# A change to a kernel

A Trainium2 kernel in raw Bass for eight cores. Each change is traced through the code before it is run; then its result is given, and at the end why.

## The inputs

From the reference program:

~~~python
kernel_name = 'mk_seq_postln_d1_jaxref_1024_2b0b7f'
~~~

The reference program's inputs, by name, type and shape, before any split over the cores:

~~~text
L0_attn_x: float32 [4, 4096, 1024]
L0_attn_W_in: float32 [1024, 3072]
L0_attn_b_in: float32 [3072]
L0_attn_k0: float32 [1, 1024, 128]
L0_attn_k1: float32 [1, 1024, 128]
L0_attn_gamma: float32 [1024]
L0_attn_beta: float32 [1024]
L0_attn_W_out: float32 [1024, 1024]
L0_attn_b_out: float32 [1024]
L0_ffn_norm1_w: float32 [1024]
L0_ffn_w1: float32 [4096, 1024]
L0_ffn_act_scale: float32 [1]
L0_ffn_act_bias: float32 [1]
L0_ffn_norm2_w: float32 [4096]
L0_ffn_w2: float32 [1024, 4096]
~~~

## The kernel

This version passes the check below. Parts that the changes do not touch are left out, as marked.

~~~python
import numpy as np
import ml_dtypes
import concourse.bass as bass
import concourse.mybir as mybir
from concourse.bass_utils import run_bass_kernel_spmd
F32 = mybir.dt.float32
BF16 = mybir.dt.bfloat16
F16 = mybir.dt.float16
F8 = mybir.dt.float8e4
OP = mybir.AluOpType
ACT = mybir.ActivationFunctionType
AX = mybir.AxisListType.X
BFnp = ml_dtypes.bfloat16
D = 1024
OPROJ = 3072
HID = 4096
KS = 128
TILE = 128
NHALO = 2
NT = 16
NALL = NHALO + NT
NWELEM = float(HID * D)
# ... lines 23 to 26 left out
    S = np.asarray(sgn, np.float64).copy()
    quarter = (P % 64 == 0)
    v0 = np.select([P == 0, P == 64, P == 128, P == 192], [0.0, 1.0, 0.0, -1.0])
    S = np.where(quarter, S * v0, S)
    P = np.where(quarter, 64, P)
    return P.astype(np.float32), S.astype(np.float32)
def _host_consts():
# ... lines 34 to 38 left out
        P, S = _phase_pair(phase, np.broadcast_to(np.asarray(sgn, np.float64),
                                                  P0.shape))
# ... lines 41 to 51 left out
    fr = np.arange(128)[:, None]
    j = np.arange(128, 256)[None, :]
    ph1 = fr * j + 64
    sg1 = np.where(fr == 0, 1.0 / N, 2.0 / N) * np.ones_like(j, dtype=np.float64)
    put("winv1", ph1, sg1)
    put("nwinv1", ph1, -sg1)
    ph2 = fr * j
# ... lines 59 to 62 left out
    kk = np.arange(KS)[:, None]
    put("mc", kk * f + 64, 1.0)
    phi = kk * f
# ... lines 66 to 68 left out
    phb = kk * f + 64
    phb[:, 0:1] = 128 * kk + 64
# ... lines 71 to 73 left out
    c["ones_sq"] = np.ones((128, 128), np.float32)
    return c
_CONST_SPECS = (("trig_p", [128, 1280], BF16), ("trig_s", [128, 1280], BF16),
                ("ones_sq", [128, 128], F32))
_ENGS = ("tensor", "vector", "scalar", "gpsimd", "sync")
_DMA_LANES = {"DS": 12, "DQ": 12}
_SEMS = (("T", "V", "S", "Q")
         + tuple(f"DS{i}" for i in range(_DMA_LANES["DS"]))
         + tuple(f"DQ{i}" for i in range(_DMA_LANES["DQ"])))
_INC = {"tensor": "T", "vector": "V", "scalar": "S", "gpsimd": "Q"}
class Sch:
# ... lines 85 to 89 left out
    def _flat(toks):
        out = []
        def rec(d):
            if not d:
                return
            if isinstance(d, tuple) and len(d) == 2 and isinstance(d[0], str):
                out.append(d)
# ... lines 97 to 99 left out
        rec(tuple(toks))
        return tuple(out)
    def op(self, eng, fn, after=(), inc=True):
        sem = _INC[eng] if inc else None
        if sem:
            self.cnt[sem] += 1
        self.ops[eng].append((fn, self._flat(after), sem, 1))
        return (sem, self.cnt[sem]) if sem else None
    def dma(self, eng, out, in_, after=(), **kw):
        q = "DQ" if eng == "gpsimd" else "DS"
        sem = f"{q}{self.lane[q]}"
        self.lane[q] = (self.lane[q] + 1) % _DMA_LANES[q]
        after = self._flat(after)
        if self.cnt[sem] > 0:
            after = after + ((sem, self.cnt[sem]),)
        self.cnt[sem] += 16
        self.ops[eng].append((lambda e: e.dma_start(out=out, in_=in_, **kw), after, sem, 16))
        return (sem, self.cnt[sem])
    def everything(self):
        return tuple((s, v) for s, v in self.cnt.items() if v > 0)
    def replay(self, eng_name, e, sems):
        waited = {}
        for fn, after, sem, by in self.ops[eng_name]:
            need = {}
            for s, v in after:
# ... lines 125 to 149 left out
def build_nc():
# ... lines 151 to 156 left out
    x_halo = din("x_halo", [NHALO * TILE, D])
    hm = din("hm", [128, NHALO])
    W_in = din("W_in", [D, OPROJ])
    b_in = din("b_in", [1, OPROJ])
# ... lines 161 to 163 left out
    W_out = din("W_out", [D, D])
    b_out = din("b_out", [1, D])
    nw1_r = din("nw1_r", [1, D])
    w1_t = din("w1_t", [D, HID])
    as_i = din("as_i", [1, 1])
    ab_i = din("ab_i", [1, 1])
    nw2_r = din("nw2_r", [1, HID])
    w2_t = din("w2_t", [HID, D])
# ... lines 172 to 177 left out
    ones_sq = A("ones_sq", [128, 128], F32)
    trig = A("trig", [128, 7 * 128], BF16)
    hm_s = A("hm_s", [128, NHALO], F32)
# ... lines 181 to 184 left out
    ln = {p: A("ln" + p, [128, 5 * NALL], F32) for p in "12"}
    xp_t = [A("xp0", [128, D], BF16)]
    stat = A("stat", [128, 8 * NT], F32)
    ch = A("ch", [128, 8 * 2 * NT], F32)
    mv3 = A("mv3", [128, 5 * NT], F32)
# ... lines 190 to 192 left out
    stg = [A(f"stg{i}", [128, 1024], F32) for i in range(3)]
    stg7 = A("stg7", [128, 1024], F32)
    o_wq1 = ar.cur
    wq1 = A("wq1", [128, 8 * HID], F8)
# ... lines 197 to 200 left out
    Wo = A("Wo", [128, 8 * D], BF16)
    o_K = ar.cur
    Ktab = [[A(f"K{k}{n}", [128, D], BF16) for n in "CIB"] for k in range(2)]
# ... lines 204 to 207 left out
    xr = [A(f"xr{i}", [128, D], F32) for i in range(4)]
    o_xn = ar.cur
    xn = [A(f"xn{i}", [128, D], BF16) for i in range(2)]
# ... lines 211 to 221 left out
    xpo = A("xpo", [128, D], BF16)
# ... lines 223 to 225 left out
    stg += [A(f"stg{i}", [128, 1024], F32) for i in range(3, 7)] + [stg7]
# ... lines 227 to 231 left out
    gamma_s = A("gamma_s", [128, 8], F32)
    beta_s = A("beta_s", [128, 8], F32)
    assert ar.cur <= o_x2 + D * 2
    ar.cur = o_free
    wq2b = A("wq2b", [128, 16 * D], F8)
    ar.cur = o_free + 8 * D
    t1 = [A("t1_0", [128, D], F32)]
    sqj = [A("sqj0", [128, D], BF16)]
    q16 = [A("q16_0", [128, D], F16)]
    assert ar.cur == o_free + 8 * D * 2
    t1.append(A("t1_1", [128, D], F32))
    sqj.append(A("sqj1", [128, D], BF16))
    q16 += [A(f"q16_{i}", [128, D], F16) for i in (1, 2)]
    xp_t += [A(f"xp{i}", [128, D], BF16) for i in (1, 2)]
    xq2o = [A("xq2o0", [128, D], BF16)]
    assert ar.cur == o_free + 16 * D * 2
    nw2r = A("nw2r", [128, HID], BF16)
    xq2o.append(A("xq2o1", [128, D], BF16))
    xq1T1 = A("xq1T1", [128, D], BF16)
    assert ar.cur <= o_free + 24 * D * 2
    ar.cur = o_K
    t2f = {2: A("t2f2", [128, D], F32)}
    ar.cur = o_K + 3 * D * 2
    t2f[3] = A("t2f3", [128, D], F32)
    ar.cur = o_beff
    t2f[0], t2f[1] = (A(f"t2f{i}", [128, D], F32) for i in range(2))
    ar.cur = o_xr + 2 * D * 4
    r1s = [A(f"r1s{i}", [128, D], F32) for i in range(2)]
    ar.cur = o_xn
    xq1 = A("xq1", [128, D], BF16)
    xq1T = [A("xq1T0", [128, D], BF16), xq1T1]
    nw1r = A("nw1r", [128, D], BF16)
    ar.cur = o_v
    xq2T = [A(f"xq2T{i}", [128, D], BF16) for i in range(4)]
    assert ar.cur == o_y1
    out_t = A("outb", [128, D], F32)
    sch = Sch()
    op, dma = sch.op, sch.dma
    from contextlib import ExitStack
    ctx = ExitStack()
    ps = [ctx.enter_context(nc.psum_tensor(f"ps{i}", [128, 1024], F32)) for i in range(4)]
    sems = {s: ctx.enter_context(nc.semaphore("sem_" + s)) for s in _SEMS}
    free = {}
    F = free.get
    turn = [0, 1, 2, 3]
    def rot():
        i = turn.pop(0)
        turn.append(i)
        return i, F(f"ps{i}")
    def half(i, h):
        return ps[i][:, h * 512:(h + 1) * 512]
    def act(out, in_, func, after=(), **kw):
        return op("scalar", lambda e: e.activation(out, in_, func, **kw), after)
    def tt(out, a, b, o, after=()):
        return op("vector", lambda e: e.tensor_tensor(out, a, b, o), after)
    def ts(out, a, s1, s2, o0, o1=None, after=()):
        if o1 is None:
            return op("vector", lambda e: e.tensor_scalar(out, a, s1, None, o0), after)
        return op("vector", lambda e: e.tensor_scalar(out, a, s1, s2, o0, o1), after)
    def stt(out, a, s, b, o0, o1, after=()):
        return op("vector", lambda e: e.scalar_tensor_tensor(out, a, s, b, o0, o1), after)
    def table(sid, after=()):
        op("scalar", lambda e: e.add_instruction(mybir.InstLoadActFuncSet(
# ... lines 295 to 308 stand in the diff
        tok_c = op("vector", (lambda i, val: lambda e: e.memset(cc[:, i:i + 1], val))(i, val))
    eps5, eps8, nmagic = (cc[:, i:i + 1] for i in range(3))
    def xsrc(j):
        return x_halo[j * TILE:(j + 1) * TILE, :] if j < NHALO else \
            x_own[(j - NHALO) * TILE:(j - NHALO + 1) * TILE, :]
    tok_x, tok_ln1, tok_xn, tok_xnT, tok_xadd = {}, {}, {}, {}, {}
    tok_v, tok_x1, tok_x2, tok_y1, tok_y2, tok_y2T = {}, {}, {}, {}, {}, {}
    tok_r, tok_ln2, tok_st, out_ps = {}, {}, {}, {}
    def xload(j):
        tok_x[j] = dma("sync", xr[j % 4][:], xsrc(j), (F(f"xr{j % 4}"),))
    tok_tp = dma("sync", tg[0][:], dram["c_trig_p"])
    tok_ts = dma("sync", tg[1][:], dram["c_trig_s"])
    tok_bt = dma("sync", beta_s[:], beta_t)
    tok_gm = dma("sync", gamma_s[:], gamma_t)
    tok_kT = [dma("sync", stg[3 + k_][:], kT_d[k_]) for k_ in range(2)]
# ... lines 324 to 330 stand in the diff
        g, c = divmod(p, 8)
        tok_wst[p] = dma("gpsimd", wst[p % 8][:],
                         W_in[c * 128:(c + 1) * 128, g * D:(g + 1) * D], after)
    for p in range(8):
        wst_load(p)
    _tp = 2.0 * np.pi
    _chi = float(np.float32(_tp / 256.0))
    _clo = float(np.float32(_tp / 256.0 - np.float64(_chi)))
    _thi = float(np.float32(_tp))
    _tlo = float(np.float32(_tp - np.float64(_thi)))
    tok_trig = {}
    def trig_sin():
        tP, tA, tB, tC = (tg[i][:] for i in (0, 2, 3, 4))
        k = ts(tA, tP, _chi, None, OP.mult, after=(tok_tp,))
        k = stt(tB, tP, _clo, tA, OP.mult, OP.add, (k,))
# ... lines 346 to 354 stand in the diff
        tok_trig["f"] = tt(trig[:], tg[4][:, 0:896], tg[1][:, 0:896], OP.mult)
# ... lines 356 to 381 stand in the diff
                         (tok_xn[j], F(f"xnT{j % 3}")), transpose=True)
# ... lines 383 to 389 stand in the diff
            wst_load(p + 8, (tok_cast[p], tok_acc[p]))
    def cast(p):
        g, c = divmod(p, 8)
        tok_cast[p] = tok_wg[g] = act(
            Wg[g][:, c * D:(c + 1) * D], wst[p % 8][:], ACT.Identity,
            (tok_wst[p], tok_gm, F("tg") if g else None), scale=gamma_s[:, c:c + 1])
        refill(p)
# ... lines 397 to 427 stand in the diff
        i, fr = rot()
        mm = None
        for h in range(2):
# ... lines 431 to 437 stand in the diff
        i, fr = rot()
        mm = None
        for h in range(2):
            for c in range(8):
                mm = op("tensor", (lambda h, c: lambda e: e.matmul(
                    half(i, h), xnT[j % 3][:, c * 128:(c + 1) * 128],
                    Wg[g][:, c * D + h * 512:c * D + (h + 1) * 512],
                    start=(c == 0), stop=(c == 7)))(h, c),
                    (tok_xnT[j], tok_wg[g], fr) if h == 0 and c == 0 else (),
                    inc=(h == 1 and c == 7))
# ... lines 448 to 457 stand in the diff
        if j < NHALO:
            t = ts(dst[:], dst[:], hm_s[:, j:j + 1], None, OP.mult, after=(t, tok_hm))
        tok_v[j] = t
    def proj_gate(j, g):
        i, mm = project(j, g)
        dst = (x1_b, x2_b)[g - 1]
        t = tt(dst[:], ps[i][:], beff[g][:], OP.add, (mm, tok_beff[g], F(f"x{g}")))
        free[f"ps{i}"] = t
        (tok_x1, tok_x2)[g - 1][j] = t
        if j == NALL - 1:
            seam(g, mm, t)
    def conv_fwd(k_, prev, cur, tp, tc):
        banks = []
        for a, b in (("wf1a", "wf1b"), ("wf2a", "wf2b")):
            i, fr = rot()
            mm = None
            for h in range(2):
                s = slice(h * 512, (h + 1) * 512)
                op("tensor", (lambda a, i, h, s: lambda e: e.matmul(
                    half(i, h), wf[a], prev[:, s], start=True, stop=False))(a, i, h, s),
                    (fr, tp, tok_trig["f"]), inc=False)
                mm = op("tensor", (lambda b, i, h, s: lambda e: e.matmul(
                    half(i, h), wf[b], cur[:, s], start=False, stop=True))(b, i, h, s),
                    (tc,), inc=(h == 1))
            banks.append((i, mm))
        return banks
    def conv_prod(k_, banks):
        toks = []
        for n, (re, tab) in enumerate(((0, 0), (0, 1), (1, 1), (1, 2))):
            i, mm = banks[re]
            toks.append(tt(Pb[n][:], ps[i][:], Ktab[k_][tab][:], OP.mult,
                           (mm, tok_K[k_], F(f"Pb{n}"))))
            free[f"ps{i}"] = toks[-1]
        free[f"K{k_}"] = toks[-1]
        return toks
    def conv_inv(toks):
        i, fr = rot()
        mm = None
        for n, w in enumerate(("winv1", "winv2", "nwinv1", "winv2")):
            for h in range(2):
                s = slice(h * 512, (h + 1) * 512)
                mm = op("tensor", (lambda n, w, h, s: lambda e: e.matmul(
                    half(i, h), wf[w], Pb[n][:, s], start=(n == 0), stop=(n == 3),
                    skip_group_check=True))(n, w, h, s),
                    (fr, toks[n]), inc=(n == 3 and h == 1))
        for n in range(4):
            free[f"Pb{n}"] = mm
        return i, mm
    def gate1(j, i, mm):
        tok_y1[j] = tt(y1[j % 2][:], ps[i][:], x1_b[:], OP.mult,
                       (mm, tok_x1[j], F(f"y1_{j % 2}")))
        free[f"ps{i}"] = tok_y1[j]
        free["x1"] = tok_y1[j]
    def gate2(j, i, mm):
        tok_y2[j] = tt(y2[:], ps[i][:], x2_b[:], OP.mult, (mm, tok_x2[j], F("y2")))
        free[f"ps{i}"] = tok_y2[j]
        free["x2"] = tok_y2[j]
        tok_y2T[j] = dma("sync", y2T[:].rearrange("p (j r) -> p j r", j=8), y2[:],
                         (tok_y2[j], F("y2T")), transpose=True)
        free["y2"] = tok_y2T[j]
    def project_out(j):
        i, fr = rot()
        mm = None
        for h in range(2):
            for c in range(8):
                mm = op("tensor", (lambda h, c: lambda e: e.matmul(
                    half(i, h), y2T[:, c * 128:(c + 1) * 128],
                    Wo[:, c * D + h * 512:c * D + (h + 1) * 512],
                    start=(c == 0), stop=(c == 7)))(h, c),
                    (tok_y2T[j], tok_wo, fr) if h == 0 and c == 0 else (),
                    inc=(h == 1 and c == 7))
        free["y2T"] = mm
        out_ps[j] = (i, mm)
    def residual(j):
        i, mm = out_ps[j]
        b = xr[j % 4]
        tok_r[j] = stt(b[:], b[:], 2.0, ps[i][:], OP.mult, OP.add, (mm, tok_xadd[j]))
        free[f"ps{i}"] = tok_r[j]
    def w_piece(w, n):
        if w == 0:
            c, dc = divmod(n, 8)
            return (w1_t[dc * 128:(dc + 1) * 128, c * 1024:(c + 1) * 1024],
                    wq1[:, dc * HID + c * 1024:dc * HID + (c + 1) * 1024])
        return (w2_t[n * 128:(n + 1) * 128, :],
                (wq2a, wq2b)[n // 16][:, (n % 16) * D:(n % 16 + 1) * D])
    jobs = [("sum", 0, n) for n in range(32)] + [("sum", 1, n) for n in range(8)]
    for n in range(24):
# ... lines 545 to 552 stand in the diff
    jnext = [None] * 128
    first = []
    seen = {}
    for k_, b_ in enumerate(jbuf):
        if b_ in seen:
            jnext[seen[b_]] = k_
        else:
            first.append(k_)
        seen[b_] = k_
    jload = [None] * 128
    tok_wsum = [[None] * 32, [None] * 32]
    tok_wqd = {}
    tok_scale = [None, None]
    njob = [0]
    def job_load(k_):
        kind, w, n = jobs[k_]
        b = jbuf[k_]
        jload[k_] = dma("gpsimd", stg[b][:], w_piece(w, n)[0], (F(f"stg{b}"),))
    tok_u = {}
    def whole(k_):
        kind, w, n = jobs[k_]
        if kind == "round" and k_ not in tok_u:
            assert tok_scale[w]
            b = stg[jbuf[k_]]
            tok_u[k_] = op("gpsimd", lambda e: e.tensor_scalar(
                b[:], b[:], wq[w][:, 1:2], MAGIC, OP.mult, OP.add), (jload[k_], tok_scale[w]))
    def work(count):
        for k_ in range(njob[0], min(128, njob[0] + count)):
            kind, w, n = jobs[k_]
            b = stg[jbuf[k_]]
            whole(k_)
            if k_ + 1 < 128:
                whole(k_ + 1)
            if kind == "sum":
                t = act(b[:], b[:], ACT.Abs, (jload[k_],), accum_out=wsum[w][:, n:n + 1])
                tok_wsum[w][n] = t
            else:
                dst = w_piece(w, n)[1]
                over = free["wst"] if w == 0 else F(f"stg{3 + n // 4}") if n < 16 else \
                    free["Wg0"] if n < 24 else free["q1_0"]
                t = act(dst, b[:], ACT.Sign, (tok_u[k_], tok_c, over), bias=nmagic,
                        saturate=False)
                tok_wqd[w, n] = t
            free[f"stg{jbuf[k_]}"] = t
            if jnext[k_] is not None:
                job_load(jnext[k_])
        njob[0] = min(128, njob[0] + count)
    def mean_a(w):
        free[f"tot{w}"] = op("vector", lambda e: e.reduce_sum(
            wq[w][:, 0:1], wsum[w][:], axis=AX), tuple(tok_wsum[w]))
    def mean_b(w):
        i, fr = rot()
        mm = op("tensor", lambda e: e.matmul(ps[i][:, 0:1], ones_sq[:], wq[w][:, 0:1],
                                             start=True, stop=True), (fr, free[f"tot{w}"]))
        t = ts(wq[w][:, 2:3], ps[i][:, 0:1], 1.0 / NWELEM, 1e-5, OP.mult, OP.max, (mm,))
        free[f"ps{i}"] = t
        tok_scale[w] = op("vector", lambda e: e.reciprocal(wq[w][:, 1:2], wq[w][:, 2:3]), (t,))
    def wdone(w):
        return tuple(tok_wqd[w, n] for n in range(32))
    def col(buf, n, t, i):
        return buf[:, n * t + i:n * t + i + 1]
    def round_to(dst, src, m_col, toks, h=None):
        if h is None:
            h = 1 + n16[0] % 2
            n16[0] += 1
        a = ts(q16[h][:], src, m_col, 1536.0, OP.mult, OP.add, (toks, F(f"q16_{h}")))
# ... lines 619 to 629 stand in the diff
        return {"m": m, "tm": tm, "k": kk, "tk": tk}
    tok_nw2 = []
    U, Dn = {}, {}
    n16 = [0]
# ... lines 634 to 657 stand in the diff
        for h in range(2):
            for dc in range(8):
                o = dc * HID + c * 1024 + h * 512
                mm = op("tensor", (lambda dc, h, o: lambda e: e.matmul(
                    half(i, h), xq1T[t % 2][:, dc * 128:(dc + 1) * 128], wq1[:, o:o + 512],
                    start=(dc == 0), stop=(dc == 7)))(dc, h, o),
                    (d["xT"], F(f"ps{i}"), wdone(0) if t == 0 and c == 0 else None)
                    if h == 0 and dc == 0 else (), inc=(h == 1 and dc == 7))
        if c == 3:
            free[f"xq1T{t % 2}"] = mm
        d[c] = (i, mm)
    def up_act(t, c):
        d = U[t]
        i, mm = d[c]
        r = r1s[c % 2]
        free[f"ps{i}"] = a = act(r[:], ps[i][:], ACT.Relu, (mm, d["tk"], F(f"r1s{c % 2}")),
                                 scale=d["k"])
        a = act(r[:], r[:], ACT.Square, (a,))
        a = act(t2f[c][:], r[:], ACT.Identity, (a, tok_as, tok_ab, F(f"t2f{c}")),
                scale=asab[:, 0:1], bias=asab[:, 1:2])
        a = act(sqj[1][:], t2f[c][:], ACT.Square, (a, F("sqj1")), accum_out=col(ss2, 4, t, c))
        free["sqj1"] = a
        d["a", c] = a
    def up_dve(t, c):
        a = U[t]["a", c]
        b = tt(t2f[c][:], t2f[c][:], nw2r[:, c * 1024:(c + 1) * 1024], OP.mult, (a, tok_nw2[0]))
        m = op("vector", lambda e: e.reduce_max(col(am2, 4, t, c), t2f[c][:], axis=AX,
                                                apply_absolute_value=True), (b,))
        e_ = Dn.setdefault(t, {"ss": [], "t": [], "am": [], "xT": []})
        e_["ss"].append(a)
        e_["t"].append(b)
        e_["am"].append(m)
    def up(t, c, i):
        up_mm(t, c, i)
        up_act(t, c)
        up_dve(t, c)
    def quant2(t):
        d = Dn[t]
        ss, am = col(stat, 8, t, 2), col(stat, 8, t, 3)
        a = op("vector", lambda e: e.reduce_sum(ss, ss2[:, 4 * t:4 * t + 4], axis=AX),
# ... lines 698 to 704 stand in the diff
        free[f"t2f{c}"], q = round_to((o, f"xq2o{c % 2}"), t2f[c][:], d["m"], (d["tm"], d["t"][c]))
        x = dma("sync", xq2T[c][:].rearrange("p (j r) -> p j r", j=8), o[:],
                (q, F(f"xq2T{c}")), transpose=True)
        free[f"xq2o{c % 2}"] = x
        d["xT"].append(x)
    def down(t, c):
        i = 2 + t % 2
        d = Dn[t]
        mm = None
        for h in range(2):
            for q in range(8):
                n = c * 8 + q
                o = (n % 16) * D + h * 512
                mm = op("tensor", (lambda q, n, h, o: lambda e: e.matmul(
                    half(i, h), xq2T[c][:, q * 128:(q + 1) * 128],
                    (wq2a, wq2b)[n // 16][:, o:o + 512], start=(c == 0 and q == 0),
                    stop=(c == 3 and q == 7), skip_group_check=True))(q, n, h, o),
                    (d["xT"][c], F(f"ps{i}") if c == 0 else None, wdone(1) if t == 0 else None)
                    if h == 0 and q == 0 else (), inc=(h == 1 and q == 7))
        free[f"xq2T{c}"] = mm
        d["mm"] = mm
    def add_stats(t):
        d = Dn[t]
        i = 2 + t % 2
        a = stt(out_t[:], ps[i][:], d["k"], xp_t[t % 3][:], OP.mult, OP.add,
                (d["mm"], d["tk"], F("outb")))
        free[f"ps{i}"] = a
        free[f"xp{t % 3}"] = a
        bs = bnst[:, 12 * (t % 2):12 * (t % 2) + 12]
# ... lines 734 to 745 stand in the diff
        for b in (("t1_1", "sqj1", "q16_1", "q16_2", "xp1", "xp2", "xq2o0") if g == 1 else
                  ("xq2o1", "xq1T1")):
            free[b] = mm
# ... lines 749 to 758 stand in the diff
        tok_st[j] = dma("sync", sc_xp[(j - NHALO) * TILE:(j - NHALO + 1) * TILE, :], xpo[:], (t,))
        free["xpo"] = tok_st[j]
    def first_fwd(i):
        f1 = conv_fwd(0, v_b[(i - 1) % 2], v_b[i % 2], tok_v[i - 1], tok_v[i])
        free[f"v{(i + 1) % 2}"] = free["v"] = f1[1][1]
        return conv_prod(0, f1)
    def first_inv(i, p1):
        gate1(i, *conv_inv(p1))
    def bias_out(j):
        tok_xadd[j] = op("gpsimd", lambda e: e.tensor_tensor(
# ... lines 769 to 814 stand in the diff
        if i + 1 < NALL:
            proj_v(i + 1)
        elif i == NALL - 1:
            free["r1s0"] = F("xr2")
# ... lines 819 to 839 stand in the diff
            up_dve(0, 2)
            up_dve(0, 3)
# ... lines 842 to 927 stand in the diff
        mean = None
# ... lines 929 to 944 stand in the diff
    for c in range(2):
        free[f"xq2T{c}"] = free["v"]
    free["xq2T2"], free["xq2T3"] = free["x1"], free["x2"]
    free["outb"] = (F("y1_0"), F("y1_1"))
    for s in range(1, NT + 2):
        t, p, o = s, s - 1, s - 2
        if 0 <= p < NT:
            quant2(p)
            for c in range(3):
                round2(p, c)
        if 0 <= o < NT:
            add_stats(o)
        if t + 1 < NT:
            xp_load(t + 1)
        if t < NT:
            up(t, 0, 0)
            up(t, 1, 1)
        if 0 <= o < NT:
            norm(o)
        if 0 <= p < NT:
            down(p, 0)
            round2(p, 3)
        if t + 1 < NT:
            quant1(t + 1)
        if t < NT:
            up(t, 2, 0)
        if 0 <= p < NT:
            down(p, 1)
        if t < NT:
            up(t, 3, 1)
        if 0 <= p < NT:
            down(p, 2)
            down(p, 3)
    final = sch.everything()
    with nc.Block() as block:
        @block.sync
        def _(e):
            sch.replay("sync", e, sems)
            for s, v in final:
                e.wait_ge(sems[s], v)
        @block.tensor
        def _(e):
            sch.replay("tensor", e, sems)
        @block.vector
        def _(e):
            sch.replay("vector", e, sems)
        @block.scalar
        def _(e):
            sch.replay("scalar", e, sems)
        @block.gpsimd
        def _(e):
            sch.replay("gpsimd", e, sems)
    ctx.close()
    return nc
def kernel(L0_attn_x, L0_attn_W_in, L0_attn_b_in, L0_attn_k0, L0_attn_k1,
           L0_attn_gamma, L0_attn_beta, L0_attn_W_out, L0_attn_b_out,
           L0_ffn_norm1_w, L0_ffn_w1, L0_ffn_act_scale, L0_ffn_act_bias,
           L0_ffn_norm2_w, L0_ffn_w2):
    x = np.ascontiguousarray(np.asarray(L0_attn_x, dtype=np.float32))
    B, T, _ = x.shape
    consts = _host_consts()
    nc = build_nc()
    shared = {
        "W_in": np.ascontiguousarray(np.asarray(L0_attn_W_in, np.float32)),
        "b_in": np.ascontiguousarray(np.asarray(L0_attn_b_in, np.float32)).reshape(1, OPROJ),
# ... lines 1010 to 1015 left out
        "W_out": np.ascontiguousarray(np.asarray(L0_attn_W_out, np.float32)),
# ... lines 1017 to 1021 left out
        "nw2_r": np.ascontiguousarray(np.asarray(L0_ffn_norm2_w, np.float32)).reshape(1, HID),
# ... lines 1023 to 1026 left out
    zeros_halo = np.zeros((NHALO * TILE, D), np.float32)
    hm0 = np.zeros((128, NHALO), np.float32)
    hm1 = np.ones((128, NHALO), np.float32)
    in_maps = []
    for core in range(8):
# ... lines 1032 to 1038 left out
        else:
            m["x_halo"] = np.ascontiguousarray(x[b, s - NHALO * TILE:s])
            m["hm"] = hm1
        in_maps.append(m)
    res = run_bass_kernel_spmd(nc, in_maps, core_ids=list(range(8)))
    out = np.empty((B, T, D), res.results[0]["out"].dtype)
    for core in range(8):
# ... lines 1046 to 1049 left out
~~~

## The check

Each version is built for the chip and then run in the instruction-level simulator with its race detector on. The run must end, and the outputs must be finite and agree with the reference within bounds. A version can fail by a data race, a semaphore race, a deadlock, NaN or inf, wrong values, a read of memory that it has not written, or a refusal by the build. The simulator fills memory that was never written with NaN and refuses most reads of bytes that still belong to an earlier tile. The race detector takes semaphore waits and drains, with what follows from them, as order. Queue order serves between TensorE's matmuls and transposes, except in the row-tile case below; on another engine it does not order a compute instruction's write after an earlier compute instruction's read, whatever the distance. It also counts as data races, when nothing orders them, two engines on one PSUM bank and 32-partition quadrant, reads included; two matmuls from different row tiles of one tiling mode into one bank and quadrant; and two Pool instructions in which different Q7 cores both read or both write the same 16 partitions, the cores being counted from each operand's start partition. A wait on an engine's compute instruction covers its earlier compute instructions. Most reads of SBUF or PSUM bytes last written under another tensor's name are refused, padding included.

## Change 1, to the kernel above

~~~diff
--- before.py
+++ after.py
@@ -295,14 +295,14 @@
             name=nc.get_next_instruction_name(), act_func_set_id=sid, ins=[], outs=[])),
            after, inc=False)
     from concourse.hw_specs import get_activation_tables
-    sin_set = sqrt_set = None
+    sin_set = log_set = None
     for _i, _funcs in enumerate(get_activation_tables(nc.m.arch).values()):
         fs = set(_funcs)
         if sin_set is None and ACT.Sin in fs:
             sin_set = _i
-        if sqrt_set is None and {ACT.Identity, ACT.Square, ACT.Relu, ACT.Abs, ACT.Sign,
-                                 ACT.Sqrt}.issubset(fs):
-            sqrt_set = _i
+        if log_set is None and {ACT.Identity, ACT.Square, ACT.Relu, ACT.Abs, ACT.Sign,
+                                ACT.Ln, ACT.Exp}.issubset(fs):
+            log_set = _i
     MAGIC = 12582912.0
     tok_c = None
     for i, val in enumerate((1e-5, 1e-8, -MAGIC)):
@@ -324,7 +324,11 @@
     xload(0)
     xload(1)
     tok_ones = dma("sync", ones_sq[:], dram["c_ones_sq"])
-    tok_bin = [dma("sync", stg[g][0:1, :], b_in[:, g * D:(g + 1) * D]) for g in range(3)]
+    acc = stg[5:8]
+    tok_bin = []
+    for g in range(3):
+        z = op("vector", (lambda g: lambda e: e.memset(acc[g][:], 0.0))(g))
+        tok_bin.append(dma("sync", acc[g][0:1, :], b_in[:, g * D:(g + 1) * D], (z,)))
     tok_hm = dma("sync", hm_s[:], hm)
     tok_wst = [None] * 24
     def wst_load(p, after=()):
@@ -346,9 +350,8 @@
         k = ts(tA, tP, 128.5, None, OP.is_gt, after=(k,))
         k = stt(tC, tA, -_thi, tB, OP.mult, OP.add, (k,))
         k = stt(tB, tA, -_tlo, tC, OP.mult, OP.add, (k,))
-        table(sin_set)
         tok_trig["s"] = act(tC, tB, ACT.Sin, (k,))
-        table(sqrt_set)
+        table(log_set)
     def trig_signs():
         k = tok_trig["s"]
         tok_trig["k"] = tt(trigk[:], tg[4][:, 896:1280], tg[1][:, 896:1280], OP.mult, (k, tok_ts))
@@ -356,26 +359,21 @@
         free["tg"] = tok_trig["f"]
     wf = {n: trig[:, i * 128:(i + 1) * 128] for i, n in enumerate(_TRIG_NAMES[:7])}
     km = [trigk[:, i * 128:(i + 1) * 128] for i in range(3)]
+    def rsqrt(tmp, dst, src, n, eps, after):
+        a = act(tmp, src, ACT.Ln, (after, tok_c), scale=1.0 / n, bias=eps)
+        return act(dst, tmp, ACT.Exp, (a,), scale=-0.5)
     def ln_stats(pre, j, buf, sink, after):
-        o = 5 * j
-        nmu, var, std, rs, nmr = (ln[pre][:, o + i:o + i + 1] for i in range(5))
-        a = act(sink[:], buf[:], ACT.Identity, after, scale=-1.0 / (32.0 * D), accum_out=nmu)
-        b = act(sink[:], buf[:], ACT.Square, (a,), scale=1.0 / 32.0, bias=nmu, accum_out=var)
-        return act(std, var, ACT.Sqrt, (b, tok_c), bias=eps5)
-    def ln_tiny(pre, j, tok):
-        o = 5 * j
-        nmu, var, std, rs, nmr = (ln[pre][:, o + i:o + i + 1] for i in range(5))
-        a = op("vector", lambda e: e.reciprocal(rs, std), (tok,))
-        return ts(nmr, nmu, rs, 32.0, OP.mult, OP.mult, (a,))
+        nmu, sq, lv, rs, nmr = (ln[pre][:, 5 * j + i:5 * j + i + 1] for i in range(5))
+        a = act(sink[:], buf[:], ACT.Identity, after, scale=-1.0 / D, accum_out=nmu)
+        b = act(sink[:], buf[:], ACT.Square, (a,), bias=nmu, accum_out=sq)
+        b = rsqrt(lv, rs, sq, D, eps5, b)
+        return act(nmr, nmu, ACT.Identity, (b,), scale=rs)
     def ln_norm(pre, j, buf, dst, tok):
-        o = 5 * j
-        rs, nmr = ln[pre][:, o + 3:o + 4], ln[pre][:, o + 4:o + 5]
+        rs, nmr = ln[pre][:, 5 * j + 3:5 * j + 4], ln[pre][:, 5 * j + 4:5 * j + 5]
         return act(dst[:], buf[:], ACT.Identity, (tok,), scale=rs, bias=nmr)
-    def ln1_stats(j):
+    def ln1(j):
         t = ln_stats("1", j, xr[j % 4], xn[j % 2], (tok_x[j], F(f"xn{j % 2}")))
-        tok_ln1[j] = ln_tiny("1", j, t)
-    def ln1_norm(j):
-        tok_xn[j] = ln_norm("1", j, xr[j % 4], xn[j % 2], tok_ln1[j])
+        tok_xn[j] = ln_norm("1", j, xr[j % 4], xn[j % 2], t)
         if j < NHALO:
             free[f"xr{j % 4}"] = tok_xn[j]
         tok_xnT[j] = dma("sync", xnT[j % 3][:].rearrange("p (j r) -> p j r", j=8), xn[j % 2][:],
@@ -383,7 +381,6 @@
         free[f"xn{j % 2}"] = tok_xnT[j]
     tok_wg = [None] * 3
     tok_beff = [None] * 3
-    acc = (stg[5], stg[6], stg[5])
     tok_cast, tok_acc = [None] * 24, [None] * 24
     def refill(p):
         if p + 8 < 24 and tok_cast[p] and tok_acc[p]:
@@ -397,31 +394,21 @@
     def beta_sum(p):
         g, c = divmod(p, 8)
         w = wst[p % 8]
-        if c == 0:
-            tok_acc[p] = ts(acc[g][:], w[:], beta_s[:, 0:1], None, OP.mult,
-                            after=(tok_wst[p], tok_bt, F(f"acc{g}")))
-        else:
-            tok_acc[p] = stt(acc[g][:], w[:], beta_s[:, c:c + 1], acc[g][:], OP.mult, OP.add,
-                             (tok_wst[p], tok_acc[p - 1]))
+        tok_acc[p] = stt(acc[g][:], w[:], beta_s[:, c:c + 1], acc[g][:], OP.mult, OP.add,
+                         (tok_wst[p], tok_acc[p - 1] if c else (tok_bt, tok_bin[g])))
         refill(p)
     def bias(g):
         i, fr = rot()
         mm = None
         for h in range(2):
-            op("tensor", (lambda h: lambda e: e.matmul(
-                half(i, h), ones_sq[:], acc[g][:, h * 512:(h + 1) * 512], start=True, stop=False,
-                skip_group_check=True))(h), (fr, tok_acc[8 * g + 7], tok_ones), inc=False)
             mm = op("tensor", (lambda h: lambda e: e.matmul(
-                half(i, h), ones_sq[0:1, :], stg[g][0:1, h * 512:(h + 1) * 512],
-                start=False, stop=True, skip_group_check=True))(h), (tok_bin[g],), inc=(h == 1))
+                half(i, h), ones_sq[:], acc[g][:, h * 512:(h + 1) * 512], start=True,
+                stop=True))(h), (fr, tok_acc[8 * g + 7], tok_ones), inc=(h == 1))
         tok_beff[g] = act(beff[g][:], ps[i][:], ACT.Identity, (mm,))
         free[f"ps{i}"] = tok_beff[g]
-        free[f"stg{g}"] = mm
-        if g == 0:
-            free["acc2"] = mm
+        free[f"stg{5 + g}"] = mm
         if g == 2:
             free["wst"] = (tok_cast[23], tok_acc[23])
-            free["stg5"] = free["stg6"] = mm
             free["x2"] = (tok_K[0], tok_K[1], tok_cast[23], tok_acc[23])
     tok_K = [None, None]
     def filter_part(k_, n):
@@ -431,7 +418,7 @@
             mm = op("tensor", (lambda h: lambda e: e.matmul(
                 half(i, h), km[n], stg[3 + k_][:, h * 512:(h + 1) * 512],
                 start=True, stop=True))(h), (fr, tok_trig["k"], tok_kT[k_]), inc=(h == 1))
-        tok_K[k_] = act(Ktab[k_][n][:], ps[i][:], ACT.Identity, (mm,))
+        tok_K[k_] = op("vector", lambda e: e.tensor_copy(Ktab[k_][n][:], ps[i][:]), (mm,))
         free[f"ps{i}"] = tok_K[k_]
         free[f"stg{3 + k_}"] = mm
     def project(j, g):
@@ -448,10 +435,15 @@
         if g == (2 if j >= 2 else j):
             free[f"xnT{j % 3}"] = mm
         return i, mm
-    def proj_v(j):
-        i, mm = project(j, 0)
+    v_ps = {}
+    def proj_v(j, out=True):
+        v_ps[j] = project(j, 0)
         if j == NALL - 1:
-            free["Wg0"] = mm
+            free["Wg0"] = free["sqj0"] = free["t1_0"] = free["q16_0"] = v_ps[j][1]
+        if out:
+            proj_v_out(j)
+    def proj_v_out(j):
+        i, mm = v_ps[j]
         dst = v_b[j % 2]
         t = tt(dst[:], ps[i][:], beff[0][:], OP.add, (mm, tok_beff[0], F(f"v{j % 2}")))
         free[f"ps{i}"] = t
@@ -545,8 +537,7 @@
         jobs += [("round", 0, n), ("sum", 1, 8 + n)]
     jobs += [("round", 0, n) for n in range(24, 32)]
     jobs += [("round", 1, n) for n in range(32)]
-    ring = (6, 0, 1, 2, 5)
-    jbuf = [ring[k % 5] for k in range(96)]
+    jbuf = [k % 8 for k in range(96)]
     for n in range(32):
         may = [0, 1, 2, 7] + [b for b in (4, 5, 6) if n < 4 * (b - 3)]
         jbuf.append(min(may, key=lambda b: max([-1] + [k for k, x in enumerate(jbuf) if x == b])))
@@ -619,11 +610,9 @@
         free[f"q16_{h}"] = b = ts(dst[0][:], q16[h][:], -1536.0, None, OP.add,
                                   after=(a, F(dst[1])))
         return a, b
-    def scale_chain(t, pre, ss, amax, n, w, ss_tok, amax_tok):
-        std, rs, c, ic, m, kk = (col(ch, 8, 2 * t + pre, i) for i in range(6))
-        a = act(std, ss, ACT.Sqrt, (ss_tok, tok_c), scale=1.0 / n, bias=eps8)
-        a = op("vector", lambda e: e.reciprocal(rs, std), (a,))
-        cts = ts(c, amax, rs, 1e-5, OP.mult, OP.max, (a, amax_tok))
+    def scales(t, pre, amax, w, rs_tok, amax_tok):
+        lv, rs, c, ic, m, kk = (col(ch, 8, 2 * t + pre, i) for i in range(6))
+        cts = ts(c, amax, rs, 1e-5, OP.mult, OP.max, (rs_tok, amax_tok))
         a = op("vector", lambda e: e.reciprocal(ic, c), (cts,))
         tm = ts(m, ic, rs, 127.0, OP.mult, OP.mult, (a,))
         tk = ts(kk, c, wq[w][:, 2:3], 1.0 / 127.0, OP.mult, OP.mult)
@@ -634,24 +623,31 @@
     def xp_load(t):
         U[t] = {"ld": dma("sync", xp_t[t % 3][:], sc_xp[t * TILE:(t + 1) * TILE, :],
                           (F(f"xp{t % 3}"), tok_st[t + NHALO]))}
-    def quant1(t):
+    def quant1_act(t):
         d = U[t]
         k = min(t, 1)
-        xp = xp_t[t % 3]
-        ss, am = col(stat, 8, t, 0), col(stat, 8, t, 1)
-        a = act(sqj[k][:], xp[:], ACT.Square, (d["ld"], F(f"sqj{k}")), accum_out=ss)
-        free[f"sqj{k}"] = a
-        b = tt(t1[k][:], xp[:], nw1r[:], OP.mult, (d["ld"], tok_nw1[0], F(f"t1_{k}")))
+        ss = col(stat, 8, t, 0)
+        d["sq"] = free[f"sqj{k}"] = act(sqj[k][:], xp_t[t % 3][:], ACT.Square,
+                                        (d["ld"], F(f"sqj{k}")), accum_out=ss)
+        d["rs"] = rsqrt(col(ch, 8, 2 * t, 0), col(ch, 8, 2 * t, 1), ss, D, eps8, d["sq"])
+    def quant1_dve(t):
+        d = U[t]
+        k = min(t, 1)
+        am = col(stat, 8, t, 1)
+        b = tt(t1[k][:], xp_t[t % 3][:], nw1r[:], OP.mult, (d["ld"], tok_nw1[0], F(f"t1_{k}")))
         c = op("vector", lambda e: e.reduce_max(am, t1[k][:], axis=AX,
                                                 apply_absolute_value=True), (b,))
-        d.update(scale_chain(t, 0, ss, am, D, 0, a, c))
+        d.update(scales(t, 0, am, 0, d["rs"], c))
         free[f"t1_{k}"], q = round_to((xq1, "xq1"), t1[k][:], d["m"], (d["tm"], b),
                                       0 if t == 0 else None)
         if t == 0:
-            free["q1_0"] = (a, q)
+            free["q1_0"] = (d["sq"], q)
         d["xT"] = dma("sync", xq1T[t % 2][:].rearrange("p (j r) -> p j r", j=8), xq1[:],
                       (q, F(f"xq1T{t % 2}")), transpose=True)
         free["xq1"] = d["xT"]
+    def quant1(t):
+        quant1_act(t)
+        quant1_dve(t)
     def up_mm(t, c, i):
         d = U[t]
         mm = None
@@ -698,7 +694,8 @@
                tuple(d["ss"]))
         b = op("vector", lambda e: e.reduce_max(am, am2[:, 4 * t:4 * t + 4], axis=AX),
                tuple(d["am"]))
-        d.update(scale_chain(t, 1, ss, am, HID, 1, a, b))
+        a = rsqrt(col(ch, 8, 2 * t + 1, 0), col(ch, 8, 2 * t + 1, 1), ss, HID, eps8, a)
+        d.update(scales(t, 1, am, 1, a, b))
     def round2(t, c):
         d = Dn[t]
         o = xq2o[c % 2]
@@ -734,12 +731,13 @@
         for h in range(2):
             b = op("vector", (lambda h: lambda e: e.bn_stats(
                 bs[:, h * 6:(h + 1) * 6], out_t[:, h * 512:(h + 1) * 512]))(h), (a,))
-        d["mv"] = op("vector", lambda e: e.bn_aggr(mv3[:, 5 * t:5 * t + 2], bs), (b,))
+        b = op("vector", lambda e: e.bn_aggr(mv3[:, 5 * t:5 * t + 2], bs), (b,))
+        d["mv"] = ts(mv3[:, 5 * t:5 * t + 1], mv3[:, 5 * t:5 * t + 1], -1.0, None, OP.mult,
+                     after=(b,))
     def norm(t):
-        mu, var, std, rs, nmr = (col(mv3, 5, t, i) for i in range(5))
-        a = act(std, var, ACT.Sqrt, (Dn[t]["mv"], tok_c), bias=eps5)
-        a = op("vector", lambda e: e.reciprocal(rs, std), (a,))
-        a = stt(nmr, mu, -1.0, rs, OP.mult, OP.mult, (a,))
+        nmu, var, lv, rs, nmr = (col(mv3, 5, t, i) for i in range(5))
+        a = rsqrt(lv, rs, var, 1, eps5, Dn[t]["mv"])
+        a = act(nmr, nmu, ACT.Identity, (a,), scale=rs)
         a = act(out_t[:], out_t[:], ACT.Identity, (a,), bias=nmr, scale=rs)
         free["outb"] = dma("sync", out_d[t * TILE:(t + 1) * TILE, :], out_t[:], (a,))
     def seam(g, mm, t):
@@ -749,10 +747,9 @@
         if g == 2:
             tok_nw2.append(dma("gpsimd", nw2r[:], nw2_r[0, :].partition_broadcast(128), (mm,)))
             free["t2f0"] = free["t2f1"] = (t, tok_xadd[NALL - 1])
-    def ln2_stats(j):
-        return ln_stats("2", j, xr[j % 4], xpo, (tok_r[j], F("xpo")))
-    def ln2_norm(j):
-        t = ln_norm("2", j, xr[j % 4], xpo, tok_ln2[j])
+    def ln2(j):
+        t = ln_stats("2", j, xr[j % 4], xpo, (tok_r[j], F("xpo")))
+        t = ln_norm("2", j, xr[j % 4], xpo, t)
         free[f"xr{j % 4}"] = t
         if j + 4 < NALL:
             xload(j + 4)
@@ -769,46 +766,51 @@
             xr[j % 4][:], xr[j % 4][:], bo[:], OP.add), (tok_xn[j], tok_boh))
     def step(i, w_a=0, w_b=0, mean=None):
         c2 = NHALO <= i - 1 < NALL
-        done = NHALO <= i - 2 < NALL
         c1 = i < NALL
         if c2:
             f2 = conv_fwd(1, y1[(i - 2) % 2], y1[(i - 1) % 2], tok_y1[i - 2], tok_y1[i - 1])
             free[f"y1_{i % 2}"] = f2[1][1]
-        if done:
+        if i < NALL and NHALO <= i - 2:
             residual(i - 2)
-        if i + 1 < NALL:
-            ln1_norm(i + 1)
-        if done:
-            s2 = ln2_stats(i - 2)
+        if mean is not None:
+            mean_a(mean)
         if c2:
             p2 = conv_prod(1, f2)
+        if i >= NALL and i - 2 < NALL:
+            if i == NALL:
+                up_dve(0, 0)
+            residual(i - 2)
         if c1:
             proj_gate(i, 1)
         if i == NALL - 2:
+            xp_load(0)
             tok_nw1.append(dma("gpsimd", nw1r[:], nw1_r[0, :].partition_broadcast(128),
                                (F("xnT0"),)))
         if i == NALL - 1:
             xp_load(1)
         if mean is not None:
-            mean_a(mean)
+            mean_b(mean)
         if i == NALL:
             up_mm(0, 1, rot()[0])
         if c2:
             gate2(i - 1, *conv_inv(p2))
-        if done:
-            tok_ln2[i - 2] = ln_tiny("2", i - 2, s2)
         if i == NALL:
+            quant1_dve(1)
             free["r1s1"] = F("xr3")
             free["t2f3"] = F("K1")
             up_act(0, 1)
             up_dve(0, 1)
             up_mm(0, 2, rot()[0])
             up_mm(0, 3, rot()[0])
-        work(w_a)
-        if done:
-            ln2_norm(i - 2)
+        if NHALO <= i - 2 < NALL:
+            ln2(i - 2)
         elif i == 3:
             xload(5)
+        if i == NALL - 1:
+            quant1_act(1)
+        work(w_a)
+        if i + 2 < NALL:
+            ln1(i + 2)
         if c1:
             proj_gate(i, 2)
             p1 = first_fwd(i)
@@ -819,21 +821,15 @@
             free["t2f2"] = F("K0")
             up_mm(0, 0, rot()[0])
             up_act(0, 0)
-        if mean is not None:
-            mean_b(mean)
+        if i == NALL - 2:
+            quant1_act(0)
         work(w_b)
         if c1:
             first_inv(i, p1)
-        if i + 2 < NALL:
-            ln1_stats(i + 2)
         if i + 1 < NALL:
             bias_out(i + 1)
         if i == NALL - 2:
-            xp_load(0)
-            quant1(0)
-        elif i == NALL - 1:
-            up_dve(0, 0)
-            quant1(1)
+            quant1_dve(0)
         elif i == NALL:
             up_act(0, 2)
             up_act(0, 3)
@@ -842,86 +838,74 @@
         if c2:
             project_out(i - 1)
     tok_nw1 = []
+    def both(*ps_):
+        for p in ps_:
+            cast(p)
+            beta_sum(p)
+    table(sin_set)
+    cast(0)
+    cast(1)
     trig_sin()
     beta_sum(0)
     beta_sum(1)
     trig_signs()
-    for p in range(3):
-        cast(p)
-    beta_sum(2)
     filter_part(0, 0)
-    cast(3)
-    beta_sum(3)
+    both(2)
     filter_part(0, 1)
-    ln1_stats(0)
+    ln1(0)
+    both(3)
     filter_part(0, 2)
-    ln1_norm(0)
-    cast(4)
-    beta_sum(4)
+    both(4)
     filter_part(1, 0)
-    ln1_stats(1)
+    ln1(1)
+    both(5)
     filter_part(1, 1)
-    cast(5)
-    beta_sum(5)
+    both(6)
     filter_part(1, 2)
-    ln1_norm(1)
+    both(7)
     xload(2)
     xload(3)
-    for p in (6, 7):
-        cast(p)
-        beta_sum(p)
+    proj_v(0, False)
+    proj_v(1, False)
     bias(0)
-    for p in (8, 9):
-        cast(p)
-        beta_sum(p)
-    proj_v(0)
-    cast(10)
-    beta_sum(10)
-    proj_v(1)
-    ln1_stats(2)
-    for p in (11, 12):
-        cast(p)
-        beta_sum(p)
-    ln1_norm(2)
+    both(8, 9)
+    proj_v_out(0)
+    proj_v_out(1)
+    both(10)
+    ln1(2)
+    both(11, 12)
     p1 = first_fwd(1)
     xload(4)
-    for p in (13, 14, 15):
-        cast(p)
-        beta_sum(p)
+    both(13, 14)
     proj_v(2)
+    both(15)
+    ln1(3)
     bias(1)
     proj_gate(1, 1)
-    ln1_stats(3)
+    both(16, 17)
     first_inv(1, p1)
-    for p in (16, 17):
-        cast(p)
-        beta_sum(p)
-    ln1_norm(3)
     proj_gate(2, 1)
-    for p in (18, 19):
-        cast(p)
-        beta_sum(p)
+    both(18, 19)
     p1 = first_fwd(2)
-    for p in (20, 21):
-        cast(p)
-        beta_sum(p)
+    both(20, 21)
     proj_v(3)
+    both(22, 23)
+    ln1(4)
     first_inv(2, p1)
-    for p in (22, 23):
-        cast(p)
-        beta_sum(p)
+    for k_ in first[:4]:
+        job_load(k_)
     tok_bo = dma("gpsimd", bo[:], b_out[0, :].partition_broadcast(128))
     tok_as = dma("sync", asab[:, 0:1], as_i[0, :].partition_broadcast(128))
     tok_ab = dma("sync", asab[:, 1:2], ab_i[0, :].partition_broadcast(128))
+    tok_wo = tuple(dma("gpsimd", Wo[:, c * D:(c + 1) * D], W_out[c * 128:(c + 1) * 128, :])
+                   for c in range(8))
     bias(2)
     proj_gate(2, 2)
-    ln1_stats(4)
-    tok_wo = tuple(dma("gpsimd", Wo[:, c * D:(c + 1) * D], W_out[c * 128:(c + 1) * 128, :])
-                   for c in range(8))
+    work(4)
     tok_boh = ts(bo[:], bo[:], 0.5, None, OP.mult, after=(tok_bo,))
     bias_out(2)
     bias_out(3)
-    for k_ in first:
+    for k_ in first[4:]:
         job_load(k_)
     done_sum = [False, False]
     for i in range(3, NALL + 2):
@@ -929,16 +913,14 @@
         for w, last in ((0, 31), (1, 87)):
             if njob[0] > last and not done_sum[w]:
                 mean, done_sum[w] = w, True
-        if i <= 10:
-            step(i, 3, 6, mean)
-        elif i <= 15:
-            step(i, 3, 5, mean)
+        if i <= 15:
+            step(i, *((6, 2) if mean is None else (3, 5)), mean)
         elif i == 16:
-            step(i, 0, 8, mean)
+            step(i, 4, 6, mean)
         elif i == 17:
-            step(i, 3, 3, mean)
+            step(i, 3, 4, mean)
         elif i == 18:
-            step(i, 2, 0, mean)
+            step(i, 3, 0, mean)
         else:
             step(i, 0, 0, mean)
     assert njob[0] == 128 and all(done_sum)
~~~

### Trace

1. Hunks in order.
 - Table choice: `log_set` (Ln, Exp) replaces `sqrt_set`.
 - b_in: `acc = stg[5:8]` is zeroed by memset, then row 0 is loaded.
 - `trig_sin`: `table(sin_set)` leaves it, and `table(log_set)` stays.
 - LayerNorm: `rsqrt`, `ln_stats` and `ln1` run wholly on ScalarE, using the `ln` columns.
 - `beta_sum` and `bias`: one matmul per half. `filter_part` evacuates on VectorE.
 - `proj_v` is split and adds frees for sqj0, t1_0 and q16_0.
 - `jbuf = k % 8`.
 - `scales`, `quant1_act`, `quant1_dve`, `quant2`: `ch` columns.
 - `add_stats` and `norm`: the mean in `mv3` is negated.
 - `ln2` is merged, `step` and the prologue are reordered, and the work counts change.

2. Table set. If no set held Identity, Square, Relu, Abs, Sign, Ln and Exp, `log_set` would be None. The Trainium skill's ScalarE page names `natural_log_exp_and_others` with exp and ln, and says cheap functions ride in every set. Sign and Square are not named as filler there, though they share the 1-ULP class. A small risk remains. `cast(0)` and `cast(1)` run Identity under `sin_set`, which is filler. Sin follows, then `table(log_set)` precedes every Ln and Exp.

3. acc rows. `z` writes all of stg5, stg6 and stg7. The DMA of row 0 waits `z`. The first `stt` waits `(tok_bt, tok_bin[g])`, so the memset is reached through the DMA. Later pieces wait `tok_acc[p - 1]`. The sum over partitions of acc is beta·W plus b_in once, so `ones_sq` yields the same bias. `free["stg{5+g}"] = mm` guards the job loads.

4. LayerNorm algebra. `nmu = -sum/D`, `sq = sum (x+nmu)^2`, `Ln(sq/D+1e-5)`, then Exp at scale -0.5 gives rs, and `nmr = nmu*rs`. Each instruction waits its predecessor's token. A zero halo gives ln(1e-5), which is finite. In `norm`, `bn_aggr` is waited by the in-place negation, and ACT waits that token. The out_t rewrite follows it as well.

5. Does any PSUM pair get reused while unevacuated? `filter_part` takes ps 0,1,2,3,0,1. `proj_v(0,False)` takes ps2, `proj_v(1,False)` ps3 and `bias(0)` ps0. `proj_v_out(0)` and `proj_v_out(1)` come before the next rot that could return ps2. Safe.
 Step 18 enters with `project_out(16)` on the last-taken pair d. conv_fwd takes a and b, `residual(16)` frees d, `up_mm(0,1)` takes c and conv_inv takes d. `up_act(0,1)` frees c, then a and b serve `up_mm(0,2)` and `up_mm(0,3)`. `project_out(17)` takes c. No stale free is used.

6. `ln1` now runs two ahead. In step i, `ln1(i+2)` needs `tok_x[i+2]`, loaded by `ln2(i-2)` just above it. Step 3 has `xload(5)`, and `xload(4)` precedes `ln1(4)`. xnT slot (i+2)%3 equals (i-1)%3, freed by `proj_gate(i-1,2)` in the previous step. For i=3 that is `proj_gate(2,2)` in the prologue. The last is `ln1(17)` at i=15, slot 2. `nw1r` at i=16 waits `F("xnT0")`, which is `project(15,2)`. Later uses of slot 0: none.

7. Job counts. After `work(4)` njob is 4. Steps 3 to 6 bring 12, 20, 28, 36. Step 7 sees 36>31, issues `mean_a` and `mean_b` before `work(3)`, and ends at 44. Round 40 therefore finds `tok_scale[0]`. Steps 8 to 13 reach 92. Step 14 sees 92>87, issues mean 1 and ends at 100, so round 96 has its scale. Then 108, 118, 125, 128. The assert holds.

8. Dictionary keys in `work`. k=112 (n=16) needs `free["Wg0"]`. Step 16 starts at 108, `work(4)` ends with 111, then `proj_v(17)` sets the key before `work(6)`. k=120 (n=24) needs `free["q1_0"]`. It falls in step 17, while `quant1_dve(0)` ran at the end of step 16. Present.

9. Ring buffers. stg3 is used last by k=91, and round 1 n=0 waits `F("stg3")`. `may` from k=96 gives 0,1,2,4,5,6,7,0,1,2,6,7. stg4 ends at n=3 (<4), stg5 at n=4 (<8), stg6 at n=10 (<12). Could `whole(k_+1)` read a `jload` still None? That would need neighbours on one buffer, and the oldest-first choice never yields it. stg3's first load waits filter_part's matmul.

10. Overlay at quant1(0). sqj0, t1_0 and q16_0 lie on Wg0. `free[...] = v_ps[j][1]` is set by `proj_v(17)` in step 16, before `quant1_act(0)`. xq1 lies on xn0, and no `free["xq1"]` exists at first use. The t1_0 write waits PE's projection 17, PE having earlier waited `tok_xnT[16]`, so the transpose reading xn0 has landed. The same argument with `tok_xnT[17]` covers xq1T0. `quant1_act(1)` in step 17 follows `proj_gate(17,1)`, whose seam frees xp1 and sqj1. `quant1_dve(1)` in step 18 follows seam 2 for xq1T1.

11. Tail overlays. r1s0 takes `F("xr2")` after `ln2(14)` at step 16. r1s1 takes `F("xr3")` at step 18, after `ln2(15)`. `t2f0` waits the seam token and `tok_xadd[17]`, emitted at step 16. `up_dve(0,0)` at step 18 waits its act and `tok_nw2`. Its PSUM pair was already freed by `up_act(0,0)`.

12. `scales`: `cts` waits `rs_tok`, and `tk` has no wait of its own but follows the reciprocal, which waited `cts`. `ch` columns are per t and pre, so none is reused. `filter_part` copies PSUM to SBUF bf16 on VectorE, which is legal, and `conv_prod` waits `tok_K`. `free["x2"]` includes both.

13. Earlier Wo loads. They carry no `after` wait of their own in either version. The gpsimd queue ahead of them still holds the refills that wait on casts up to piece 15. The arena lines around Wo are left out, so nothing is claimed beyond that.

14. Deadlock and semaphores. Every token waited on is emitted earlier in program order, so no cycle forms. The lanes still wait their previous count.

15. Weighing. No fault was met. The riskiest new access is the sqj0/t1_0 write over Wg0 beside xq1 over xn0, closed by `free["sqj0"] = free["t1_0"] = ... v_ps[j][1]`. The residue is the set lookup for Ln and Exp with Sign. The forecast is a pass.

Verdict before the run: it passes the check (chance of passing: 86 in 100).

### Result

The version passed the check. It also gave the right result on a Trainium2 chip.

## Why change 1 passed

A near version failed with a data race:

~~~text
RaceCondition: Single-core race (core 0)
WRITE(sqj0_125) without proper synchronization with prior op READ(Wg0_67) which is PE instruction #1475, but this WRITE is only synchronized with PE instructions through #1412.
Prior Instruction I-2118 :  PE Matmult out=[dt.float32@ps1_set:[[1024, 128], [1, 512]]] in=[dt.bfloat16@Wg0_67_set+6144:[[8192, 128], [1, 512]], dt.bfloat16@xnT2_89_set+768:[[1024, 128], [1, 128]]] start_tensor_calc=False stop_tensor_calc=False tile_size=(128, 128) tile_position=(0, 0) 
[cut]
~~~

From that version to this one:

~~~diff
--- before.py
+++ after.py
@@ -440,5 +440,5 @@
         v_ps[j] = project(j, 0)
         if j == NALL - 1:
-            free["Wg0"] = v_ps[j][1]
+            free["Wg0"] = free["sqj0"] = free["t1_0"] = free["q16_0"] = v_ps[j][1]
         if out:
             proj_v_out(j)
~~~

The riskiest move is in step 16. The earlier kernel ran `quant1(0)` after `work(w_b)`. By its counts njob there was 112, so those eight jobs were round pieces 16 to 23 and waited `free["Wg0"]`. ScalarE had thus met projection 17 before it wrote sqj0.

Now `quant1_act(0)` stands before `work(w_b)`, and `work(4)` stops at job 111, so no ScalarE job has met that wait. `d["ld"]` does not cover projection 17. The wait that remains is `F("sqj0")`, filled by `free["Wg0"] = free["sqj0"] = free["t1_0"] = free["q16_0"] = v_ps[j][1]`.

The near version lacks those three keys. Its message names WRITE(sqj0) against READ(Wg0) by PE #1475, synchronized only through #1412. The printed matmul, with offset 6144 = 6·1024 in Wg0 and 768 = 6·128 in xnT2, fits c = 6, h = 0 of projection 17.

For t1_0 and q16_0 the keys are likely redundant: `proj_v_out(17)` already makes VectorE wait the same matmul. The check's rule decides: semaphore waits and drains, with what follows from them, give order between engines. The Trainium skill agrees that engines are unsynchronized.

The trace in hindsight. The forecast was right. Step 10 decided it: it put sqj0, t1_0 and q16_0 on Wg0 and closed them with `v_ps[j][1]`, set in step 16 before `quant1_act(0)`. It did not say that the old order was protected by the round jobs in `work`. The recount gives njob 4, 36, 44, 92, 100, 108, 118, 125, 128, and buffers 0,1,2,4,5,6,7,0,1,2,6,7, as written. Step 2 rested partly on a guess about Sign and Square in the Ln and Exp set; the pass and the chip run settle that a usable set exists. Step 13 left the arena around Wo open, its lines being left out; the pass raised no race there.

To carry over. When an instruction is moved ahead of others on its engine, list the waits those others made for it. If its output overlays a buffer that another engine still reads, check that its own dependency list, or a wait that its engine still meets before it, covers the last reader.
